# A change to a kernel

A Trainium2 kernel in raw Bass. Each change is traced through the code before it is run; then its result is given, and at the end why.

## The inputs

From the reference program:

~~~python
kernel_name = 'mk_perceiver_d2_seqx_r2_c17fb3'
~~~

The reference program's inputs, by name, type and shape:

~~~text
x: float32 [16, 64, 512]
ctx_1024: float32 [16, 512, 512]
mask_Bx1x1xS2_fk0: float32 [16, 1, 1, 512]
L0_xattn_Wq: float32 [512, 512]
L0_xattn_bq: float32 [512]
L0_xattn_Wk: float32 [512, 512]
L0_xattn_bk: float32 [512]
L0_xattn_Wv: float32 [512, 512]
L0_xattn_bv: float32 [512]
L0_xattn_Wo: float32 [512, 512]
L0_xattn_bo: float32 [512]
L0_attn_key: float32 [4, 512, 512]
L0_attn_value: float32 [4, 512, 512]
L0_attn_time_maa_x: float32 [512]
L0_attn_time_maa_w: float32 [512]
L0_attn_time_maa_k: float32 [512]
L0_attn_time_maa_v: float32 [512]
L0_attn_time_maa_r: float32 [512]
L0_attn_time_maa_w1: float32 [512, 128]
L0_attn_time_maa_w2: float32 [4, 32, 512]
L0_attn_time_decay: float32 [512]
L0_attn_time_decay_w1: float32 [512, 64]
L0_attn_time_decay_w2: float32 [64, 512]
L0_attn_time_faaaa: float32 [8, 64]
L0_attn_W_r: float32 [512, 512]
L0_attn_W_k: float32 [512, 512]
L0_attn_W_v: float32 [512, 512]
L0_attn_W_o: float32 [512, 512]
L0_attn_ln_w: float32 [512]
L0_attn_ln_b: float32 [512]
L0_ffn_w_gate: float32 [1408, 512]
L0_ffn_w_up: float32 [1408, 512]
L0_ffn_w_down: float32 [512, 1408]
L1_attn_q_Wv: float32 [8, 64, 64]
L1_attn_q_Wr: float32 [7, 64, 64]
L1_attn_q_Wl: float32 [7, 64, 64]
L1_attn_q_b: float32 [512]
L1_attn_k_Wv: float32 [8, 64, 64]
L1_attn_k_Wr: float32 [7, 64, 64]
L1_attn_k_Wl: float32 [7, 64, 64]
L1_attn_k_b: float32 [512]
L1_attn_v_Wv: float32 [8, 64, 64]
L1_attn_v_Wr: float32 [7, 64, 64]
L1_attn_v_Wl: float32 [7, 64, 64]
L1_attn_v_b: float32 [512]
L1_attn_o_Wv: float32 [8, 64, 64]
L1_attn_o_Wr: float32 [7, 64, 64]
L1_attn_o_Wl: float32 [7, 64, 64]
L1_attn_o_b: float32 [512]
L1_ffn_w_gate: float32 [2048, 512]
L1_ffn_w_up: float32 [2048, 512]
L1_ffn_w_down: float32 [512, 2048]
~~~

## The kernel

This version passes the check below. Parts that the changes do not touch are left out, as marked.

~~~python
import numpy as np
import concourse.bass as bass
from concourse import mybir
F32 = mybir.dt.float32
BF16 = mybir.dt.bfloat16
I32 = mybir.dt.int32
F32R = mybir.dt.float32r
ALU = mybir.AluOpType
ACT = mybir.ActivationFunctionType
AX = mybir.AxisListType
P = 128
B, T, D = 16, 64, 512
# ... lines 13 to 234 left out
def projected_attention(nc, g, d, w):
# ... lines 236 to 256 left out
        before = n_head // 2 if first else it * (n_body // 2) + (n_head + n_first - n_body) // 2
# ... lines 258 to 274 left out
    with nc.Block() as block:
# ... lines 276 to 347 left out
        def _(pe):
# ... lines 349 to 367 left out
            def scores(par, s):
                for e in range(2):
                    for i in range(2):
                        half, r = s // 2, 2 * (s % 2) + i
                        rows = slice(32 * r, 32 * r + 32)
                        last = nc.tensor.matmul(score[i][e * T:(e + 1) * T, :], w.QS[par][rows, 2 * half + e, :],
                                                w.KT[par][rows, 2 * half + e, :], start=True, stop=True)
                last.then_inc(score_full, 1)
# ... lines 376 to 407 left out
            scores(0, 0)
            def body(it, first, last):
# ... lines 410 to 429 left out
                for u in range(2):
                    for s in range(DOUBLES):
                        u1, s1 = following(u, s)
                        n = b0 * PAIRS + (u * PAIRS + 2 * s)
                        if not (last and u1 == 2):
# ... lines 435 to 438 left out
                            scores(u1 % 2, s1)
# ... lines 440 to 538 left out
        def _(dve):
# ... lines 540 to 573 left out
            def add_out(it, u, s, bank, before):
                t, cols = it + (u // 2 - 1), slice((s - 2) * 256, (s - 1) * 256)
                dve.wait_ge(work_full[bank], before + 1)
                nc.vector.tensor_tensor(g.X[:, t, cols], g.X[:, t, cols], work[bank][:, 0:256], ALU.add).then_inc(x_done, 1)
# ... lines 578 to 618 left out
            def body(it, first, last):
                b0 = it * 2
                uses = bank_uses(first, last)
                for u in range(2):
                    for s in range(DOUBLES):
# ... lines 624 to 640 left out
                        if ("out", u, s) in uses:
                            if s == 2:
                                dve.wait_ge(bias_added, it + u // 2)
                            add_out(it, u, s, *work_bank(it, first, last, ("out", u, s)))
                if last:
                    finish_heads(B - 1, 1)
                    dve.wait_ge(bias_added, TILES)
                    add_out(it, 2, 2, *work_bank(it, first, last, ("out", 2, 2)))
                    add_out(it, 2, 3, *work_bank(it, first, last, ("out", 2, 3)))
# ... lines 650 to 661 left out
def cross_attention(nc, g, d, w):
# ... lines 663 to 677 left out
    with nc.Block() as block:
# ... lines 679 to 719 left out
        def _(pe):
# ... lines 721 to 732 left out
            def scores(k):
                b, s = k // DOUBLES, k % DOUBLES
                half = s // 2
                pe.wait_ge(key_ready, b * CH + 2 * half + 2)
                for e in range(2):
                    c = 2 * half + e
                    for i in range(2):
                        rows = slice(32 * (2 * (s % 2) + i), 32 * (2 * (s % 2) + i) + 32)
                        last = nc.tensor.matmul(score[2 * (k % 2) + i][e * T:(e + 1) * T, :], w.QT[rows, c, b * T:(b + 1) * T],
                                                w.KT[b % 2][rows, c, :], start=True, stop=True)
                last.then_inc(score_full, 1)
# ... lines 744 to 777 left out
            for k in range(2):
                scores(k)
            pe.wait_ge(key_ready, CH)
            for k in range(STEPS):
# ... lines 782 to 785 left out
                if k + 2 < STEPS:
                    scores(k + 2)
# ... lines 788 to 796 left out
        def _(act):
# ... lines 798 to 805 left out
            def heads_copy(b):
                act.wait_ge(half_full, 2 * b + 2)
                nc.scalar.activation(w.headsT[b % 2][:, :], pv[:, 0:256], ACT.Copy).then_inc(heads_out, 1)
# ... lines 809 to 812 left out
            for k in range(STEPS):
# ... lines 814 to 825 left out
                if s == 0 and b > 0:
                    heads_copy(b - 1)
            heads_copy(B - 1)
# ... lines 829 to 1311 left out
    w.weights_loaded, w.zeroed = g.sems.take("sp_weights_loaded"), g.sems.take("sp_zeroed")
    def zeros(pool):
        nc.gpsimd.memset(w.band[0:64, :, :, 192:256], 0.0).then_inc(w.zeroed, 1)
        nc.gpsimd.memset(w.band[64:P, :, :, 0:64], 0.0).then_inc(w.zeroed, 1)
    def loads(sp):
        sp.dma_start(w.sparse[:, :], d.sparse).then_inc(w.weights_loaded, 16)
        for i, name in enumerate("qkvo"):
            for half, win, c0, c1, src, b0 in band_blocks(name, d):
                sp.dma_start(w.band[half * 64:(half + 1) * 64, i, c0:c1, win * 64:(win + 1) * 64],
                             src[b0:b0 + 2 * (c1 - c0) - 1:2].rearrange("c s t -> s c t")).then_inc(w.weights_loaded, 16)
    return loads, zeros
BANK_ORDER = [0, 4, 1, 5, 2, 6, 3, 7]
def sparse_projections(nc, g, w):
    s = lambda n: g.sems.take(f"sp_{n}")
    full, taken, bias_added = s("full"), s("taken"), s("bias_added")
    tokens = lambda j: slice(j // CH * 512, (j // CH + 1) * 512)
    with nc.Block() as block:
        @block.gpsimd
        def _(pool):
            for t in range(TILES):
                nc.gpsimd.tensor_tensor(g.X[:, t, :], g.X[:, t, :], g.rows[:, 3, :], ALU.add).then_inc(bias_added, 1)
        @block.tensor
        def _(pe):
            def from_below(i, j):
                c = j % CH
                return nc.tensor.matmul(g.bank[j][0:64, :], w.band[64:P, i, c - 1, 192:256], g.XNT[64:P, c - 1, tokens(j)],
                                        start=False, stop=True, skip_group_check=True)
            def from_above(i, j):
                c = j % CH
                return nc.tensor.matmul(g.bank[j][64:P, :], w.band[0:64, i, c + 1, 0:64], g.XNT[0:64, c + 1, tokens(j)],
                                        start=False, stop=True, skip_group_check=True)
            pe.wait_ge(w.weights_loaded, 16 * (1 + 4 * 6))
            pe.wait_ge(w.zeroed, 2)
            for i in range(2):
                for n, j in enumerate(BANK_ORDER):
                    if i > 0:
                        pe.wait_ge(taken, n + 1)
                    nc.tensor.matmul(g.bank[j][:, :], w.band[:, i, j % CH, 64:192], g.XNT[:, j % CH, tokens(j)],
                                     start=True, stop=True, skip_group_check=True)
                for k in range(8):
                    last = None
                    if (k + 4) % CH < CH - 1:
                        last = from_above(i, (k + 4) % 8)
                    if k % CH > 0:
                        last = from_below(i, k)
                    if k >= CH:
                        last.then_inc(full, 1)
            for n, j in enumerate(BANK_ORDER):
                pe.wait_ge(taken, 8 + n + 1)
                for c in range(CH):
                    for i, (kc, win, cols) in enumerate(band_terms(c)):
                        last = nc.tensor.matmul(g.bank[j][:, c * P + cols.start:c * P + cols.stop],
                                                g.XNT[:, kc, n * P:(n + 1) * P], w.band[:, 2, kc, win],
                                                start=i == 0, stop=True, skip_group_check=i > 0)
                last.then_inc(full, 1)
        @block.vector
        def _(dve):
            for i, to in enumerate((w.QT, w.kT)):
                for n, j in enumerate(BANK_ORDER):
                    dve.wait_ge(full, CH * i + n // 2 + 1)
                    nc.vector.tensor_scalar(to[:, j % CH, tokens(j)], g.bank[j][:, :], g.columns[:, j % CH, 11 + i:12 + i],
                                            SCALE if i == 0 else 1.0, ALU.add, ALU.mult).then_inc(taken, 1)
            for t, j in enumerate(BANK_ORDER):
                dve.wait_ge(full, 2 * CH + t + 1)
                for e in range(2):
                    rows = slice(e * T, (e + 1) * T)
                    for half in range(2):
                        cols = slice(half * 256, (half + 1) * 256)
                        ins = nc.vector.tensor_tensor(w.VB[half * T:(half + 1) * T, 2 * t + e, :], g.bank[j][rows, cols],
                                                      g.rows[rows, 2, cols], ALU.add)
                ins.then_inc(taken, 1)
GROUPS = B // 4
UNITS = GROUPS * 4
def sparse_attention(nc, g, w):
    s = lambda n: g.sems.take(f"sa_{n}")
    score_full, masked, max_done, shifted, exp_done = s("score_full"), s("masked"), s("max_done"), s("shifted"), s("exp_done")
    sum_done, rinv_done, scaled = s("sum_done"), s("rinv_done"), s("scaled")
    probt_full, probt_ready, heads_full, heads_ready = s("probt_full"), s("probt_ready"), s("heads_full"), s("heads_ready")
    out_full, x_done = s("out_full"), s("x_done")
    score, probt, pv, out = g.bank[0:4], g.bank[4], g.bank[5:7], g.bank[7]
# ... lines 1392 to 1398 stand in the diff
            def subtract_max(v):
                pool.wait_ge(max_done, v + 1)
                nc.gpsimd.tensor_tensor(blocks(prob(v)[:, :]), blocks(prob(v)[:, :]), spread(w.rowmax[v % 4][:, :]),
                                        ALU.subtract).then_inc(shifted, 1)
            def scale(v):
                pool.wait_ge(rinv_done, v + 1)
                nc.gpsimd.tensor_tensor(blocks(prob(v)[:, :]), blocks(prob(v)[:, :]), spread(w.rinv[v % 4][:, :]),
                                        ALU.mult).then_inc(scaled, 1)
            for v in range(UNITS + 2):
                if v < UNITS:
                    subtract_max(v)
                if v >= 2:
                    scale(v - 2)
        @block.tensor
        def _(pe):
            def scores(group):
                pe.wait_ge(masked, 4 * group)
                for half in range(2):
                    for b in range(4):
                        at, tok = b * P + half * T, slice((4 * group + b) * T, (4 * group + b + 1) * T)
                        for e in range(2):
                            for r in range(4):
                                rows = slice(32 * r, 32 * r + 32)
                                last = nc.tensor.matmul(score[r][e * T:(e + 1) * T, at:at + T], w.QT[rows, 2 * half + e, tok],
                                                        w.kT[rows, 2 * half + e, tok], start=True, stop=True)
                last.then_inc(score_full, 1)
            def turn(v):
                pe.wait_ge(scaled, v + 1)
                if v > 0:
                    pe.wait_ge(probt_ready, v)
                for b in range(4):
                    last = nc.tensor.transpose(probt[:, b * P:(b + 1) * P], prob(v)[:, b * P:(b + 1) * P], g.ident[:, :])
                last.then_inc(probt_full, 1)
            def products(v):
                group, r = v // 4, v % 4
                pe.wait_ge(probt_ready, v + 1)
                if r == 0 and group > 0:
                    pe.wait_ge(heads_ready, 2 * group)
                for e in range(2):
                    for b in range(4):
                        for half in range(2):
                            rows = slice(half * T, (half + 1) * T)
                            last = nc.tensor.matmul(pv[half][32 * r:32 * r + 32, (4 * e + b) * T:(4 * e + b + 1) * T],
                                                    w.VB[rows, 4 * group + b, e * P + 32 * r:e * P + 32 * r + 32],
                                                    w.PT[v % 2][rows, b * P + e * T:b * P + (e + 1) * T], start=True, stop=True)
                last.then_inc(heads_full, 1)
            def out_product(t):
                group = t // 2
                pe.wait_ge(heads_ready, 2 * group + 2)
                if t > 0:
                    pe.wait_ge(x_done, t)
                tok = slice(t % 2 * P, (t % 2 + 1) * P)
                for c in range(CH):
                    for i, (kc, win, cols) in enumerate(band_terms(c)):
                        last = nc.tensor.matmul(out[:, c * P + cols.start:c * P + cols.stop], w.headsT[group % 2][:, kc, tok],
                                                w.band[:, 3, kc, win], start=i == 0, stop=True, skip_group_check=i > 0)
# ... lines 1455 to 1468 stand in the diff
                act.wait_ge(heads_full, 4 * group + 4)
                for half in range(2):
                    nc.scalar.activation(w.headsT[group % 2][:, 2 * half:2 * half + 2, :].rearrange("p c n -> p (c n)"),
                                         pv[half][:, :], ACT.Copy).then_inc(heads_ready, 1)
            for v in range(UNITS + STEPS_MORE):
# ... lines 1474 to 1484 stand in the diff
                dve.wait_ge(out_full, t + 1)
                nc.vector.tensor_tensor(g.X[:, t, :], g.X[:, t, :], out[:, :], ALU.add).then_inc(x_done, 1)
            for v in range(UNITS + STEPS_MORE):
                if v < UNITS:
                    dve.wait_ge(score_full, v // 4 + 1)
                    if v >= len(w.prob):
                        dve.wait_ge(probt_full, v - len(w.prob) + 1)
                    nc.vector.tensor_tensor(blocks(prob(v)[:, :]), blocks(score[v % 4][:, :]),
                                            w.sparse[:, :].unsqueeze(1).to_broadcast([P, PAIRS, T]), ALU.add).then_inc(masked, 1)
                    dve.wait_ge(masked, v + 1)
                    nc.vector.tensor_reduce(w.rowmax[v % 4][:, :], blocks(prob(v)[:, :]), AX.X, ALU.max).then_inc(max_done, 1)
                if 2 <= v < UNITS + 2:
                    dve.wait_ge(exp_done, v - 1)
# ... lines 1498 to 1505 stand in the diff
    ones_done, total_full, mean_done = g.sems.take("ones_done"), g.sems.take("total_full"), g.sems.take("mean_done")
    with nc.Block() as block:
        @block.gpsimd
        def _(pool):
            nc.gpsimd.memset(ones, 1.0).then_inc(ones_done, 1)
        @block.tensor
        def _(pe):
            pe.wait_ge(ones_done, 1)
            nc.tensor.matmul(g.bank[0][:, 0:3], ones, g.abs_sum[:, 0:3], start=True, stop=True).then_inc(total_full, 1)
        @block.vector
        def _(dve):
            dve.wait_ge(total_full, 1)
            nc.vector.tensor_scalar(g.mean[:, 0:3], g.bank[0][:, 0:3], 1.0 / (INTER1 * D), 1e-5, ALU.mult,
                                    ALU.max).then_inc(mean_done, 1)
            dve.wait_ge(mean_done, 1)
            nc.vector.reciprocal(g.inv_mean[:, 0:3], g.mean[:, 0:3]).then_inc(mean_done, 1)
def ternary_loads(g, d, w):
    loaded = [g.sems.take(f"tern_loaded{i}") for i in range(3)]
    def loads(sp):
        for i in range(3):
            n = INTER1 if i == 2 else D
            flat = d.ternary[i].rearrange("p n -> (p n)").rearrange("(r n) -> r n", n=n)
            sp.dma_start(w.raw[i][:, :].rearrange("p (r n) -> p r n", n=n),
                         flat.rearrange("(r p) n -> p r n", p=P)).then_inc(loaded[i], 16)
    return loads, loaded
def ternary_weights(nc, g, w, loaded):
    turned = g.sems.take("tern_turned")
    copied = [g.sems.take(f"tern_copied{i}") for i in range(2)]
    PIECES, PIECE = 8, 1024
    def copy(k):
        i, j = k // PIECES, k % PIECES
        src = g.bank[k % 8][:, :].bitcast(BF16)
        if i < 2:
            return ((w.gateT, w.upT)[i][:, :, 2 * j * P:(2 * j + 2) * P].rearrange("p c (r n) -> p r c n", n=P),
                    src.rearrange("p (r c n) -> p r c n", c=CH, n=P))
        return w.downT[:, j % 2 * 8:(j % 2 + 1) * 8, j // 2 * P:(j // 2 + 1) * P], src.rearrange("p (c n) -> p c n", n=P)
    with nc.Block() as block:
        @block.tensor
        def _(pe):
            for k in range(3 * PIECES):
                i, j = k // PIECES, k % PIECES
                if j == 0:
                    pe.wait_ge(loaded[i], 16)
                if k >= 8:
                    pe.wait_ge(copied[k % 2], (k - 8) // 2 + 1)
                bank = g.bank[k % 8][:, :].bitcast(BF16)
                for c in range(PIECE // P):
                    at = j * PIECE + c * P
                    last = nc.tensor.transpose(bank[:, c * P:(c + 1) * P], w.raw[i][:, at:at + P], g.ident16[:, :])
                last.then_inc(turned, 1)
        @block.scalar
        def _(act):
            for k in range(0, 3 * PIECES, 2):
                act.wait_ge(turned, k + 1)
                nc.scalar.activation(*copy(k), ACT.Copy).then_inc(copied[0], 1)
        @block.vector
        def _(dve):
            for k in range(1, 3 * PIECES, 2):
                dve.wait_ge(turned, k + 1)
                nc.vector.tensor_copy(*copy(k)).then_inc(copied[1], 1)
def int8_tokens(nc, g, w):
    s = lambda n: g.sems.take(f"i8x_{n}")
    amax_done, clipped, steps_done, scaled, rounded = s("amax"), s("clipped"), s("steps"), s("scaled"), s("rounded")
    turned, copied = s("turned"), s("copied")
    with nc.Block() as block:
        @block.vector
        def _(dve):
            for t in range(TILES):
                nc.vector.tensor_reduce(w.amax[:, t:t + 1], g.XN[:, t, :], AX.X, ALU.max,
                                        apply_absolute_value=True).then_inc(amax_done, 1)
            dve.wait_ge(amax_done, TILES)
            nc.vector.tensor_scalar(w.xstep[:, :], w.amax[:, :], 1e-5, 1.0 / 127.0, ALU.max, ALU.mult).then_inc(clipped, 1)
            dve.wait_ge(clipped, 1)
            nc.vector.reciprocal(w.xinv[:, :], w.xstep[:, :]).then_inc(steps_done, 1)
            for i in range(2):
                nc.vector.tensor_scalar(w.worth[:, i, :], w.xstep[:, :], g.mean[:, i:i + 1], None, ALU.mult).then_inc(steps_done, 1)
            dve.wait_ge(steps_done, 3)
            for t in range(TILES):
                nc.vector.tensor_scalar(g.XN[:, t, :], g.XN[:, t, :], w.xinv[:, t:t + 1], 127.0, ALU.mult,
                                        ALU.min).then_inc(scaled, 1)
# ... lines 1586 to 1935 left out
~~~

## The check

Each version is built for the chip and then run in the instruction-level simulator with its race detector on. The run must end, and the outputs must be finite and agree with the reference within bounds. A version can fail by a data race, a semaphore race, a deadlock, NaN or inf, wrong values, a read of memory that it has not written, or a refusal by the build. The simulator fills memory that was never written with NaN and refuses most reads of bytes that still belong to an earlier tile.

## Change 1, to the kernel above

~~~diff
--- before.py
+++ after.py
@@ -1392,7 +1392,7 @@
     blocks = lambda ap: ap.rearrange("p (h k) -> p h k", k=T)
     spread = lambda ap: ap.unsqueeze(2).to_broadcast([P, PAIRS, T])
     prob = lambda v: w.prob[v % len(w.prob)]
-    STEPS_MORE = 6
+    STEPS_MORE = 8
     with nc.Block() as block:
         @block.gpsimd
         def _(pool):
@@ -1455,14 +1455,14 @@
                 last.then_inc(out_full, 1)
             scores(0)
             for v in range(UNITS + STEPS_MORE):
-                if v % 4 == 3 and v // 4 + 1 < GROUPS:
-                    scores(v // 4 + 1)
+                if v >= 8 and v % 2 == 0:
+                    out_product(v // 2 - 4)
                 if 2 <= v < UNITS + 2:
                     turn(v - 2)
+                if v % 4 == 2 and v // 4 + 1 < GROUPS:
+                    scores(v // 4 + 1)
                 if 3 <= v < UNITS + 3:
                     products(v - 3)
-                if v >= 8 and v % 4 < 2:
-                    out_product(2 * (v // 4 - 2) + v % 4)
         @block.scalar
         def _(act):
             def heads_copy(group):
@@ -1474,11 +1474,11 @@
                 if 3 <= v < UNITS + 3:
                     act.wait_ge(probt_full, v - 2)
                     nc.scalar.activation(w.PT[(v - 3) % 2][:, :], probt[:, :], ACT.Copy).then_inc(probt_ready, 1)
+                if v % 4 == 3 and 1 <= v // 4 <= GROUPS:
+                    heads_copy(v // 4 - 1)
                 if v < UNITS:
                     act.wait_ge(shifted, v + 1)
                     nc.scalar.activation(prob(v)[:, :], prob(v)[:, :], ACT.Exp).then_inc(exp_done, 1)
-                if v >= 7 and v % 4 == 3:
-                    heads_copy(v // 4 - 1)
         @block.vector
         def _(dve):
             def add_out(t):
@@ -1498,8 +1498,8 @@
                     nc.vector.tensor_reduce(w.rowsum[v % 4][:, :], blocks(prob(v - 2)[:, :]), AX.X, ALU.add).then_inc(sum_done, 1)
                     dve.wait_ge(sum_done, v - 1)
                     nc.vector.reciprocal(w.rinv[(v - 2) % 4][:, :], w.rowsum[v % 4][:, :]).then_inc(rinv_done, 1)
-                if v >= 8 and v % 4 < 2:
-                    add_out(2 * (v // 4 - 2) + v % 4)
+                if v >= 9 and v % 2 == 1:
+                    add_out((v - 9) // 2)
 R1 = INTER1 // 512
 IC1 = INTER1 // P
 def ternary_means(nc, g, ones):
~~~

### Trace

1. Hunks in order.
 - `STEPS_MORE` goes from 6 to 8, so the PE, ACT and DVE loops run v = 0..23 (UNITS = 16).
 - PE: `out_product` moves to the front of even steps v >= 8. `scores` moves from v%4==3, before `turn`, to v%4==2, after `turn` and before `products`. These touch banks 7 and 0-3, and semaphores `masked`, `heads_ready` and `x_done`.
 - ACT: `heads_copy` moves ahead of the Exp, with the guard `1 <= v // 4 <= GROUPS`. It touches banks 5-6, `w.headsT`, `heads_full` and `heads_ready`.
 - DVE: `add_out` moves to odd steps v >= 9. It touches bank 7, `g.X`, `out_full` and `x_done`.

2. Counts. `out_product(v // 2 - 4)` gives v=8:0, 10:1, 12:2, 14:3, 16:4, 18:5, 20:6, 22:7, which is eight tiles in order. `add_out((v - 9) // 2)` gives v=9:0, 11:1, ..., 23:7, also eight. `heads_copy` runs at v=7, 11, 15 and 19 for groups 0..3; v=3 has v//4=0 and v=23 has 5, both excluded. `scores` runs at v=2, 6 and 10 for groups 1..3, and v=14 fails `4 < GROUPS`. The other guards (`v < UNITS`, `UNITS + 2`, `UNITS + 3`) keep the two extra steps empty apart from out_product(7) and add_out(7). Nothing is dropped or duplicated.

3. Can `scores` one step earlier deadlock? scores(1) at PE v=2 does `pe.wait_ge(masked, 4)`, so it needs DVE's add at v=3. That add waits `probt_full >= v - len(w.prob) + 1`. The length is not printed. In the old code scores(1) stood before turn(1) with `probt_full` = 1, so 4 - len had to be at most 1, giving len >= 3. The new place comes after turn(0), again with `probt_full` = 1, so 4 - len <= 1 still holds. DVE step 2 before it needs only `exp_done` 1, which ACT gives at v=0. scores(1) is released.

4. Middle trip, scores(2) at PE v=6, after turn(4). It needs `masked` 8, the DVE add at v=7, which wants `probt_full` 8 - len <= 5; turn(4) supplies 5. DVE step 6 wants `exp_done` 5, which is exp(4) at ACT v=4, behind PT copy(1), which needs turn(1) from PE v=3. turn(4) itself needs `scaled` 5 (Pool v=6, using `max_done` 7 and `rinv_done` 5, both from DVE step 6) and `probt_ready` 4 (ACT v=6, copy(3), from turn(3) at PE v=5). No arrow points back to PE after scores(2). products(3) follows it, and neither that add nor exp(4) waits for `heads_full`.

5. Third use, scores(3) at PE v=10, now with out_product(1) ahead of it. out_product(1) needs `x_done` 1, from add_out(0) at the end of DVE step 9. That step needs `probt_full` 10 - len <= 7 (turn(6), PE v=8), `exp_done` 8 (exp(7), ACT v=7) and `out_full` 1 (PE v=8). All come before PE v=10. After turn(8), scores(3) needs `masked` 12: DVE's step 11 add wants `probt_full` 12 - len <= 9, and turn(8) makes 9. add_out(1) stands at the end of step 11, after that add, and needs `out_full` 2, already issued. It is satisfied.

6. Does `heads_copy` before the Exp stall ACT? At v=7 ACT does copy(4) (`probt_full` 5, turn(4) at PE v=6), then `act.wait_ge(heads_full, 4)`, which is products(3) at PE v=6. Those precede anything that needs exp(7): the first direct wait for it is DVE step 9's `exp_done` 8. PE v=6 needs only up to exp(4), by step 4. At v=11 `heads_full` 8 is products(7) at PE v=10, behind scores(3), which by step 5 needs DVE's step 11 add; step 10 of DVE needs `exp_done` 9, exp(8) at ACT v=8. At v=19 `heads_full` 16 is products(15) at PE v=18, behind out_product(5) with `heads_ready` 6 (ACT v=15) and `x_done` 5 (add_out(4), DVE v=17). The chain always moves forward.

7. Banks 5-6: can products(4) overwrite `pv` while ACT reads it? products(4) at PE v=7 has r=0, group 1, and waits `heads_ready` 2, both activations. products(8) waits 4, products(12) waits 6. The Trainium skill's PSUM page says two engines on one bank and quadrant at once collide; these waits keep PE off both banks until both reads finish.

8. `headsT[group % 2]` is now read later: out_product(1) is at v=10 rather than 9. heads_copy(2) rewrites slot 0 after `heads_full` 12, products(11) at PE v=14, issued after out_product(1). heads_copy(3) rewrites slot 1 after `heads_full` 16 (PE v=18), while out_product(3) is at v=14. The skill's TensorE page states that matmuls start and complete in program order, so those semaphore values imply the readers have finished.

9. Bank 7: out_product(t) waits `x_done` t and add_out(t) waits `out_full` t+1, both inside the functions and moved with them. Reads and writes alternate strictly. The first reads wait `heads_ready` 2*group+2: t=0 at v=8 needs 2 (ACT v=7), t=2 at v=12 needs 4 (ACT v=11), t=6 at v=20 needs 8 (ACT v=19).

10. Banks 0-3: scores(g) rewrites them only after `masked` 4g, raised by the adds that read them, so the earlier start is covered. Row tile r writes bank r alone.

11. Bank 4 and `PT`: turn(u) still waits `probt_ready` u, and copy(u) rewrites `PT[u % 2]` after turn(u) at PE step u+2, while its reader products(u-2) is at PE step u+1. In-order PE completion covers it. `rowmax`, `rowsum` and `rinv` rely on `probt_full` and `exp_done` waits that stayed; for example `rinv` slot reuse four units on waits for a later turn, hence a later `scaled`. Moving `add_out` removes no needed wait there.

12. Semaphores touched by moves each have one producing engine (`heads_ready` ACT, `x_done` DVE, `out_full` and `score_full` PE), so no wait can be met by a different increment. No operand, shape or allocation changes.

13. Tail: out_product(7) at PE v=22 needs `x_done` 7, add_out(6) at DVE v=21, which needs `out_full` 7 from PE v=20; add_out(7) at v=23 closes it.

14. Weighing: the riskiest move is scores(g) waiting `masked` for a DVE add that itself waits on `probt_full`; `turn(v - 2)` standing before it closes that. No fault was found, so the forecast is a pass.

Verdict before the run: it passes the check (chance of passing: 94 in 100).

### Result

The version passed the check.

## Why change 1 passed

A near version deadlocked:

~~~text
DeadlockException: Deadlock detected!
simulate(): machine quiescent with 7 timeline(s) still parked — deadlock:
  The program has branches, so an instruction said to be still to come may never run.
  Core 0: ACT is stuck at I-12997 (Activation, kernel.py:1471): sa_heads_full (Sem124) is 16 and must be >= 20. Everything found on this core that adds to it has run; PE I-12893 (Matmult, kernel.py:1441) is the last in program order.
[cut]
~~~

From that version to this one:

~~~diff
--- before.py
+++ after.py
@@ -1475,5 +1475,5 @@
                     act.wait_ge(probt_full, v - 2)
                     nc.scalar.activation(w.PT[(v - 3) % 2][:, :], probt[:, :], ACT.Copy).then_inc(probt_ready, 1)
-                if v >= 7 and v % 4 == 3:
+                if v % 4 == 3 and 1 <= v // 4 <= GROUPS:
                     heads_copy(v // 4 - 1)
                 if v < UNITS:
~~~

The near version broke in the lengthened loop. `STEPS_MORE = 8` makes the last step v = 23, and 23 % 4 == 3. ACT's old guard, `if v >= 7 and v % 4 == 3:`, was safe with `STEPS_MORE = 6`, because v stopped at 21 and the last copy was at v = 19. With eight extra steps it would also call `heads_copy(4)` for a fifth group.

`heads_copy(4)` runs `act.wait_ge(heads_full, 4 * group + 4)`, which asks for 20. `heads_full` rises only in `products`, once for each of the 16 units, so it ends at 16. The near version's message says this: `sa_heads_full` is 16 and must be >= 20, and everything that adds to it has run.

The only line that differs, `if v % 4 == 3 and 1 <= v // 4 <= GROUPS:`, gives v // 4 = 5 at v = 23. With GROUPS = 4 the call is skipped, and the copies run at v = 7, 11, 15 and 19 only. The deciding rule comes from the code and the message: a wait must not ask for more increments than the program makes.

The moved `scores`, `out_product` and `add_out` keep their own waits, and their chains run forward.

On a chip. No chip run of this version is shown, and a pass in the simulator leaves that open.

The trace in hindsight. The forecast was right. Step 2 decided it: it ran the new guard at the added last step and found "v=23 has 5, both excluded", the very call on which the near version hung. It did not go on to say that the old guard would have waited for 20 against 16. One sentence of step 6 is too narrow: it says that PE v=6 needs only up to exp(4), but `turn(4)` there waits for copy(3) at ACT v=6, which stands behind exp(5) in ACT's order. exp(5) still comes before exp(7), so the step's conclusion holds. Steps 3 to 5 take `len(w.prob)` as at least 3, inferred from the earlier passing kernel since its definition is left out; the passing run supports the new order. Step 14 named the moved `scores` as the riskiest place; the near version shows the `heads_copy` guard was another that a one-line difference could break.

To carry over. When a change lengthens a software-pipelined loop, evaluate every guard without an upper bound at the added last steps, and compare each wait it lets through with the total number of increments the program makes.
